# A change to a kernel

A Trainium2 kernel in Tile. Each change is traced through the code before it is run; then its result is given, and at the end why.

## The inputs

The reference program's inputs, by name, type and shape:

~~~text
L0_attn_a_x: float32 [4, 512, 128]
L0_attn_a_q_w: float32 [16, 64, 128]
L0_attn_a_q_b: float32 [16, 1, 64]
L0_attn_a_k_w: float32 [16, 64, 128]
L0_attn_a_k_b: float32 [16, 1, 64]
L0_attn_a_v_w: float32 [16, 64, 128]
L0_attn_a_v_b: float32 [16, 1, 64]
L0_attn_a_l_w: float32 [128, 1024]
L0_attn_a_l_b: float32 [1, 128]
L0_attn_b_w_attn: float32 [384, 128]
L0_attn_b_w_proj: float32 [128, 128]
L0_ffn_Wr: float32 [128, 16]
L0_ffn_Wg: float32 [16, 128, 64]
L0_ffn_Wu: float32 [16, 128, 64]
L0_ffn_Wd: float32 [16, 64, 128]
L0_ffn_Sg: float32 [128, 128]
L0_ffn_Su: float32 [128, 128]
L0_ffn_Sd: float32 [128, 128]
L1_attn_a_slope_rate: float32 [8, 1, 1]
L1_attn_a_qkvu_w: float32 [512, 128]
L1_attn_a_qkvu_b: float32 [512]
L1_attn_a_out_w: float32 [128, 128]
L1_attn_a_out_b: float32 [128]
L1_attn_a_theta: float32 [8, 1, 16]
L1_attn_b_w_norm_in: float32 [128]
L1_attn_b_w_norm_out: float32 [128]
L1_attn_b_router_w1: float32 [128, 64]
L1_attn_b_router_w2: float32 [64, 3]
L1_attn_b_router_b2: float32 [3]
L1_attn_b_ttt_w1: float32 [128, 32]
L1_attn_b_ttt_b1: float32 [32]
L1_attn_b_ttt_w2: float32 [32, 32]
L1_attn_b_ttt_b2: float32 [32]
L1_attn_b_lambdas: float32 [8]
L1_attn_b_slr_wq1: float32 [128, 32]
L1_attn_b_slr_wq2: float32 [128, 32]
L1_attn_b_slr_wk1: float32 [128, 32]
L1_attn_b_slr_wk2: float32 [128, 32]
L1_attn_b_slr_wv: float32 [128, 32]
L1_attn_b_slr_wo: float32 [32, 128]
L1_attn_b_slr_lam: float32 []
L1_attn_b_landmarks: float32 [64, 128]
L1_attn_b_mix_w: float32 [256, 128]
L1_attn_b_bus_compress: float32 [128, 128]
L1_attn_b_bus_expand: float32 [128, 128]
L1_attn_b_bus_publish: float32 [128, 128]
L1_ffn_W1: float32 [512, 128]
L1_ffn_b1: float32 [512]
L1_ffn_W2: float32 [128, 512]
L1_ffn_b2: float32 [128]
L2_attn_a_Wq: float32 [128, 128]
L2_attn_a_bq: float32 [128]
L2_attn_a_Wk: float32 [128, 128]
L2_attn_a_bk: float32 [128]
L2_attn_a_Wv: float32 [128, 128]
L2_attn_a_bv: float32 [128]
L2_attn_a_Wo: float32 [128, 128]
L2_attn_a_bo: float32 [128]
L2_attn_a_beta: float32 [1]
L2_attn_b_in_proj_w: float32 [512, 128]
L2_attn_b_conv_w: float32 [256, 4]
L2_attn_b_conv_b: float32 [256]
L2_attn_b_x_proj_w: float32 [96, 256]
L2_attn_b_dt_proj_w: float32 [256, 64]
L2_attn_b_dt_proj_b: float32 [256]
L2_attn_b_A_log: float32 [256, 16]
L2_attn_b_D: float32 [256]
L2_attn_b_out_proj_w: float32 [128, 256]
L2_ffn_gate_w: float32 [8, 128]
L2_ffn_gate_b: float32 [8]
L2_ffn_w1: float32 [8, 128, 176]
L2_ffn_b1: float32 [8, 176]
L2_ffn_w3: float32 [8, 128, 176]
L2_ffn_b3: float32 [8, 176]
L2_ffn_w2: float32 [8, 176, 128]
L2_ffn_b2: float32 [8, 128]
L2_ffn_sw1: float32 [128, 176]
L2_ffn_sb1: float32 [176]
L2_ffn_sw3: float32 [128, 176]
L2_ffn_sb3: float32 [176]
L2_ffn_sw2: float32 [176, 128]
L2_ffn_sb2: float32 [128]
L3_attn_a_qkv_w: float32 [128, 384]
L3_attn_a_qkv_b: float32 [384]
L3_attn_a_out_w: float32 [128, 128]
L3_attn_a_out_b: float32 [128]
L3_attn_b_in_proj_w: float32 [128, 512]
L3_attn_b_conv_w: float32 [256, 1, 4]
L3_attn_b_conv_b: float32 [256]
L3_attn_b_x_proj_w: float32 [256, 96]
L3_attn_b_dt_proj_w: float32 [64, 256]
L3_attn_b_dt_proj_b: float32 [256]
L3_attn_b_A_log: float32 [256, 16]
L3_attn_b_D_param: float32 [256]
L3_attn_b_out_proj_w: float32 [256, 128]
L3_ffn_wf: float32 [128, 128]
L3_ffn_uf: float32 [128, 128]
L3_ffn_bf: float32 [128]
L3_ffn_wi: float32 [128, 128]
L3_ffn_ui: float32 [128, 128]
L3_ffn_bi: float32 [128]
L3_ffn_wc: float32 [128, 128]
L3_ffn_uc: float32 [128, 128]
L3_ffn_bc: float32 [128]
L3_ffn_wo: float32 [128, 128]
L3_ffn_uo: float32 [128, 128]
L3_ffn_bo: float32 [128]
L3_ffn_in_c: float32 [128]
~~~

## The kernel

This version passes the check below. Parts that the changes do not touch are left out, as marked.

~~~python
from contextlib import ExitStack
import numpy as np
import concourse.bacc as bacc
import concourse.bass as bass
import concourse.tile as tile
from concourse import mybir
from concourse.bass_utils import run_bass_kernel_spmd
from concourse.masks import make_identity
F32 = mybir.dt.float32
AF = mybir.ActivationFunctionType
ALU = mybir.AluOpType
AX = mybir.AxisListType
PSUM = bass.MemoryType.PSUM
DRAM = bass.MemoryType.DRAM
P = 128
B, S, D = 4, 512, 128
NT = B * S
# ... lines 18 to 208 left out
class Net:
    def __init__(self, ctx, tc, pk, dram):
# ... lines 211 to 219 left out
        self.xT = cp.tile([P, NT], F32, name="xT")
        self.final = self.ahead = False
        self.extra = ()
        x_in = dram["x"].rearrange("b (j p) d -> p (b j) d", p=P)
        for b in range(B):
            nc.sync.dma_start(self.x[:, CB * b : CB * b + CB], x_in[:, CB * b : CB * b + CB])
        self.w, self.dram = {}, dram
# ... lines 227 to 242 left out
        for n, v in (("1e-5", 1e-5), ("1e-6", 1e-6), ("f32", 1.1920929e-07)):
            self.eps[n] = cp.tile([P, 1], F32, name="eps" + n.replace("-", "_"))
            nc.gpsimd.memset(self.eps[n], v)
        self.primed = cp.tile([P, 1], F32, name="primed")
    def load(self, pool, *groups):
        for g in groups:
            a = self.dram["w_" + g]
            self.w[g] = pool.tile([P, a.shape[1]], F32, name="w_" + g)
            self.nc.sync.dma_start(self.w[g], a)
    def load_rows(self, pool, part):
        a = self.dram[part]
# ... lines 254 to 266 left out
    def mm(self, out, lhsT, rhs, start=True, stop=True, pin=False):
        i = self.nc.tensor.matmul(out, lhsT, rhs, start=start, stop=stop)
        if pin:
            self.tc.keep_in_program_order(i)
    def tr(self, out, in_, pin=True):
# ... lines 272 to 277 left out
    def transposed(self, pp, tag, outT, tok, pin=False):
        ps = pp.tile([P, CB, P], F32, tag=tag, name="ps_tr")
        for j in range(CB):
            self.tr(ps[:, j], tok[:, j], pin)
        i = self.nc.scalar.copy(outT, ps.rearrange("p j t -> p (j t)"))
# ... lines 283 to 301 left out
    def centred(self, b, keep=lambda i: i):
        for c in range(CB * b, CB * b + CB):
            i = self.nc.vector.tensor_scalar(
# ... lines 305 to 308 left out
                ALU.subtract,
# ... lines 310 to 334 left out
    def bias_x(self, b, bias):
        xb = self.x[:, CB * b : CB * b + CB]
        bb = self.row(bias).unsqueeze(1).to_broadcast([P, CB, D])
        self.nc.gpsimd.tensor_tensor(xb, xb, bb, ALU.add)
    def add_to_x(self, b, ps, keep=lambda i: i):
        xb = self.x[:, CB * b : CB * b + CB]
        keep(self.nc.vector.tensor_tensor(xb, xb, ps, ALU.add))
        self.moments(b, keep)
    def top2(self, sp, p, probs, n):
# ... lines 344 to 348 left out
        for _ in range(2):
# ... lines 350 to 360 left out
    def softmax_tok(self, sp, logits, n):
# ... lines 362 to 366 left out
        nc.vector.tensor_tensor(e, logits, m.unsqueeze(2).to_broadcast(shape), ALU.subtract)
# ... lines 368 to 373 left out
    def L0a(self):
# ... lines 375 to 380 left out
        ):
# ... lines 382 to 387 left out
            def query(m):
                b, pr = divmod(m, 8)
                ps = pp.tile([P, S], F32, tag="mm", name="ps_q")
# ... lines 391 to 393 left out
            def key(m):
                b, pr = divmod(m, 8)
                ps = pp.tile([P, S], F32, tag="mm", name="ps_k")
# ... lines 397 to 399 left out
            def value(b, c):
                if c == 0:
                    v[b] = rp.tile([P, CB, 1024], F32, tag="v", name="v", bufs=2)
                j, h = divmod(c, 2)
                hs = slice(h * 512, h * 512 + 512)
                at = b * S + j * P
                ps = pp.tile([P, S], F32, tag="mm", name="ps_v")
                self.mm(ps, xT[:, at : at + P], vw[:, hs], pin=True)
                nc.vector.tensor_tensor(v[b][:, j, hs], ps, vb[:, hs], ALU.add)
            def scores(n):
                m, j = divmod(n, CB)
# ... lines 411 to 427 left out
                if j == CB - 1:
                    b, pr = divmod(m, 8)
# ... lines 430 to 437 left out
            def sums(n):
                m, j = divmod(n, CB)
# ... lines 440 to 457 left out
                po = pp.tile([P, D], F32, tag="mm", name="ps_o")
# ... lines 459 to 492 left out
    def experts(
        self, pools, NH, last, weighed, n, wide, gates, hidden, w2, rest, bias=False
    ):
        nc, tc = self.nc, self.tc
        sp, rp, pp, dp = pools
# ... lines 498 to 504 left out
        dram = dp.tile([n, NT], F32, name="dram")
        hc, po, wt = {}, {}, {}
        plan = Plan()
        def turn(b):
            bs = slice(b * S, b * S + S)
            self.transposed(pp, "u", cwT[:, bs], cw[:, CB * b : CB * b + CB], pin=True)
            nc.sync.dma_start(dram[:, bs], cwT[off : off + n, bs])
        def fetch(b, k):
            f0, f1 = 4 * k * P, min(4 * k + 4, weighed) * P
            wt[b, k] = rp.tile([P, 4, S], F32, name="wt", bufs=2 if bias else 3)
            while f0 < f1:
                e, r = f0 // wide, f0 // P
                to = min((e + 1) * wide, (r + 1) * P)
                nc.sync.dma_start(
                    wt[b, k][f0 % P : f0 % P + to - f0, r - 4 * k],
                    dram[e : e + 1, b * S : b * S + S].to_broadcast([to - f0, S]),
# ... lines 521 to 534 left out
                po[b] = pp.tile([P, CB, D], F32, tag="mm", name="ps_o")
# ... lines 536 to 557 left out
        for b in range(B):
            at = max(NH * b - 9, 2)
            if b > 0:
                plan.at(at, gates, b, cw[:, CB * b : CB * b + CB, off : off + n])
# ... lines 562 to 566 left out
        gates(0, cw[:, :CB, off : off + n])
        for m in range(NH * B + 4):
            if m < NH * B:
                b, k = divmod(m, NH)
# ... lines 571 to 576 left out
    def L0f(self):
        nc, tc = self.nc, self.tc
        with (
# ... lines 580 to 582 left out
            tc.tile_pool(name="l0f_d", bufs=1, space=DRAM) as dp,
        ):
            xT, rest = self.norm(pp)
            wg, wu, wd = self.W("f0_Wg"), self.W("f0_Wu"), self.W("f0_Wd")
            def gates(b, cw):
# ... lines 588 to 594 left out
            def hidden(b, m, hc):
                xb, cs = xT[:, b * S : b * S + S], slice(m * P, m * P + P)
                pg = pp.tile([P, S], F32, tag="mm", name="ps_g")
                self.mm(pg, wg[:, cs], xb, pin=True)
                pu = pp.tile([P, S], F32, tag="u", name="ps_u")
                self.mm(pu, wu[:, cs], xb, pin=True)
                sg = rp.tile([P, S], F32, name="sg")
                nc.scalar.activation(sg, pg, AF.Silu)
                nc.vector.tensor_tensor(hc[:, m], sg, pu, ALU.mult)
            self.experts((sp, rp, pp, dp), 9, P, 8, 16, 64, gates, hidden, wd, rest)
    def L0b(self):
# ... lines 606 to 609 left out
        with ExitStack() as es:
# ... lines 611 to 616 left out
            def bank(name, shape=(P, S)):
                return pp.tile(list(shape), F32, tag="mm", name=name)
# ... lines 619 to 655 left out
            steps = [(b, g, j) for b in range(B) for g in range(4) for j in (3, 2, 1, 0)]
            imp, ez = {}, {}
            def weights(n):
                b, g, j = steps[n]
                w = (j + 1) * P
                sc = [bank("ps_s") for _ in range(4)]
# ... lines 662 to 695 left out
            def importance(n):
                b, g, j = steps[n]
# ... lines 698 to 710 left out
            def choose(half):
# ... lines 712 to 721 left out
                for _ in range((DROP + 7) // 8):
                    yield
# ... lines 724 to 757 left out
            for g in range(4):
                project_q(0, g, bank("ps_qk"))
                project_k(0, g, bank("ps_qk"))
                for h, f in enumerate((project_q, project_k)):
# ... lines 762 to 766 left out
            for n in range(64 + 3):
# ... lines 768 to 784 left out
                next(choice, None)
            for _ in choice:
                pass
            choice = choose(1)
            def into_q(n):
                b, g, _ = split(n)
# ... lines 791 to 798 left out
            def values(b):
# ... lines 800 to 803 left out
                nc.scalar.copy(
# ... lines 805 to 817 left out
            def gather(n):
# ... lines 819 to 830 left out
                if j == CB - 1:
                    ot = rp.tile([P, S], F32, tag="ot", name="ot", bufs=2)
                    keep(nc.scalar.copy(ot, po[g]))
                    ots[n] = ot
            def divide(n):
                b, g, _ = split(n)
# ... lines 837 to 857 left out
            def project(b):
                px = bank("ps_x", (P, CB, D))
                for j in range(CB):
                    self.mm(
                        px[:, j], oTs[b][:, j * P : j * P + P], self.W("b0_pw"), pin=True
                    )
                self.add_to_x(b, px)
# ... lines 865 to 867 left out
            for a in range(64):
# ... lines 869 to 882 left out
                if a % 16 == 15:
                    plan.at(m + 13, turn, a // 16)
                    plan.at(m + 18, project, a // 16)
            plan.at(4 * (4 - AHEAD) + 4, into_q, 3)
            for m in range(len(stream) + 20):
                plan.run(m)
                if m < len(stream):
                    f, n, i = stream[m]
                    f(n, i)
                    if f is largest and i == 3:
                        next(choice, None)
    def ahead_of_L1a(self):
# ... lines 895 to 913 left out
        def angles(g):
# ... lines 915 to 921 left out
            nc.vector.tensor_scalar(kf, kf, MAGIC, MAGIC, ALU.add, ALU.subtract)
# ... lines 923 to 961 left out
    def L1a(self):
        nc, tc = self.nc, self.tc
        with ExitStack() as es:
# ... lines 965 to 977 left out
            def features(b, n, g):
                ps = pp.tile([P, S], F32, tag="mm", name="ps_qk")
# ... lines 980 to 983 left out
                keep(nc.scalar.activation(t, ps, AF.Silu, bias=self.W(f"a1_{n}b")[:, g : g + 1]))
# ... lines 985 to 987 left out
                ps = pp.tile([P, CB, 8, 16], F32, tag="mm", name="ps_v")
# ... lines 989 to 999 left out
            def gate(b):
                u[b] = rp.tile([P, 2, S], F32, name="u")
                for g in range(2):
                    ps = pp.tile([P, S], F32, tag="mm", name="ps_u")
                    self.mm(
                        ps,
                        self.W("a1_uw")[:, g * P : g * P + P],
                        xT[:, b * S : b * S + S],
                        pin=True,
                    )
                    keep(
                        nc.scalar.activation(
                            u[b][:, g], ps, AF.Identity, bias=self.W("a1_ub")[:, g : g + 1]
                        )
                    )
            def keys(b):
                kt[b] = rp.tile([P, 2, CB, P], F32, name="kt", bufs=1)
                for g in range(2):
                    ps = pp.tile([P, CB, P], F32, tag="mm", name="ps_tb")
                    for j in range(CB):
                        self.tr(ps[:, j], qk["k", g, b][:, j * P : j * P + P])
                    keep(nc.scalar.copy(kt[b][:, g], ps))
            def products(b):
                ps_st[b] = pp.tile([P, 2, CB, 4, 16], F32, tag="mm", name="ps_st")
# ... lines 1024 to 1059 left out
            def within(b, g):
                sc = [pp.tile([P, 2, S], F32, tag="sc", name="ps_s") for _ in range(2)]
# ... lines 1062 to 1106 left out
            def output(b):
                pm = pp.tile([P, CB], F32, tag="mm", name="ps_m")
# ... lines 1109 to 1124 left out
                px = pp.tile([P, CB, D], F32, tag="mm", name="ps_x")
# ... lines 1126 to 1136 left out
                xb = self.x[:, CB * b : CB * b + CB]
                for j in range(CB):
                    nc.vector.scalar_tensor_tensor(
                        xb[:, j], px[:, j], rs[:, j : j + 1], xb[:, j], ALU.mult, ALU.add
# ... lines 1141 to 1143 left out
            self.prime(AF.Silu)
# ... lines 1145 to 1149 left out
            gate(0)
            turned(1)
            turned(2)
            for b in range(B):
# ... lines 1154 to 1163 left out
                if b == 0:
                    self.normed(B - 1, B)
                    self.prime(AF.Silu)
# ... lines 1167 to 1171 left out
                if b + 1 < B:
# ... lines 1173 to 1175 left out
                    gate(b + 1)
# ... lines 1177 to 1181 left out
                    self.ternary(f"w{b + 1}", pp.tile([P, 1], F32, tag="mm", name="ps_w"))
# ... lines 1183 to 1186 left out
    def ternary(self, n, ps):
        nc = self.nc
        w, t, h = self.W("f1_" + n), self.tern[:, :512], self.tern[:, 512:]
        nc.vector.tensor_reduce(h, w, AX.X, ALU.add, apply_absolute_value=True)
        self.mm(ps, self.ones, h, pin=True)
# ... lines 1192 to 1194 left out
        nc.vector.scalar_tensor_tensor(w, w, h, t, ALU.is_gt, ALU.subtract)
    def L1f(self):
        nc, tc = self.nc, self.tc
        w1, w2 = self.W("f1_w1"), self.W("f1_w2")
# ... lines 1199 to 1202 left out
        ):
            xT, rest = self.norm(pp, self.there)
            for b in range(B):
                self.bias_x(b, "f1_b2")
                h = rp.tile([P, 4, S], F32, name="h")
                for m in range(4):
                    ps = pp.tile([P, S], F32, tag="mm", name="ps_h")
                    self.mm(ps, w1[:, m * P : m * P + P], xT[:, b * S : b * S + S])
# ... lines 1211 to 1229 left out
        nc.vector.tensor_reduce(m, ps, AX.X, ALU.max, negate=True)
        nc.vector.tensor_scalar(m, m, scale, None, ALU.mult)
        nc.scalar.activation(out, ps, AF.Exp, bias=m, scale=scale, accum_out=z)
        nc.vector.reciprocal(z, z)
        nc.vector.tensor_scalar(out, out, z, None, ALU.mult)
    def L1b(self):
# ... lines 1236 to 1241 left out
        ):
            def bank(name, shape, tag="mm", bufs=2):
                return pp.tile(shape, F32, tag=tag, name=name, bufs=bufs)
# ... lines 1245 to 1256 left out
            def centred(out, b, k, eng):
                for c in range(CB * b, CB * b + CB):
                    i = eng.tensor_scalar(
# ... lines 1260 to 1263 left out
                        ALU.subtract,
# ... lines 1265 to 1285 left out
            q, k, v, ema, a, aT, cT, mixed, y, t = ({} for _ in range(10))
            def project(b):
                bs = slice(b * S, b * S + S)
                ps = bank("ps_q", [64, S])
                self.mm(ps, self.W("b1_q"), xT[:, bs], pin=True)
                q[b] = rp.tile([64, S], F32, name="q")
                nc.scalar.mul(q[b], ps, SC)
                ps = bank("ps_k", [64, S])
                self.mm(ps, self.W("b1_k"), xT[:, bs], pin=True)
                k[b] = rp.tile([64, S], F32, name="k")
                nc.vector.tensor_copy(k[b], ps)
# ... lines 1297 to 1309 left out
            def score(n):
                b, j = divmod(n, CB)
# ... lines 1312 to 1329 left out
                nc.vector.scalar_tensor_tensor(
                    a[n], ps[:, 0], z[:, 0:1], e, ALU.mult, ALU.subtract
                )
            def turn_scores(n):
                b, j = divmod(n, CB)
# ... lines 1335 to 1339 left out
                nc.scalar.copy(aT[b][:, :, j * P : j * P + P], ps)
            def context(b):
# ... lines 1342 to 1345 left out
                nc.scalar.copy(cT[b], ps)
# ... lines 1347 to 1357 left out
            def out(b):
# ... lines 1359 to 1369 left out
                nc.scalar.copy(y[b], ps)
# ... lines 1371 to 1373 left out
            def finish(b0):
                m2 = ms[:, CB * b0 : CB * b0 + 2 * CB]
                self.rsqrt(m2, m2, "f32", scale=1.0 / D)
                for b in (b0, b0 + 1):
# ... lines 1378 to 1399 left out
                    xb = self.x[:, CB * b : CB * b + CB]
                    nc.gpsimd.tensor_tensor(xb, xb, y[b], ALU.add)
# ... lines 1402 to 1455 left out
            for b in range(B):
                if b + 1 < B:
                    plan.at(CB * b + 2, project, b + 1)
# ... lines 1459 to 1467 left out
            project(0)
# ... lines 1469 to 1484 left out
            for b in range(B):
# ... lines 1486 to 1489 left out
                xb = self.x[:, CB * b : CB * b + CB]
                nc.vector.scalar_tensor_tensor(
                    xb, ps.unsqueeze(1).to_broadcast([P, CB, D]), 0.1, xb, ALU.mult, ALU.add
                )
                self.moments(b)
    def L2a(self):
# ... lines 1496 to 1501 left out
        ):
            def bank(name, tag, bufs=1, shape=(P, S)):
                return pp.tile(list(shape), F32, tag=tag, name=name, bufs=bufs)
# ... lines 1505 to 1510 left out
            for m, n in enumerate("qk"):
                nc.gpsimd.tensor_tensor(
                    wd[:, m], self.W(f"a2_{n}ow"), self.W(f"a2_{n}w"), ALU.subtract
                )
                nc.vector.tensor_tensor(
                    bd[:, m, 0:1], self.W(f"a2_{n}ob"), self.W(f"a2_{n}b"), ALU.subtract
# ... lines 1517 to 1534 left out
            def project(b):
                xb = xT[:, b * S : b * S + S]
                for m, n in enumerate("qk"):
                    ps = bank("ps_d", "mm", 2)
                    self.mm(ps, wd[:, m], xb, pin=True)
                    for o in range(2):
                        t = rp.tile([P, S], F32, tag=f"{n}{o}", name="p" + n)
                        nc.scalar.activation(
                            t, ps, AF.Sigmoid, bias=bd[:, m, o : o + 1], scale=be[:, o : o + 1]
                        )
                        a[n, o, b] = t
                ps = bank("ps_v", "mm", 2)
                self.mm(ps, self.W("a2_vw"), xb, pin=True)
                a["v", b] = rp.tile([P, S], F32, name="v")
                nc.scalar.activation(a["v", b], ps, AF.Identity, bias=self.W("a2_vb"))
# ... lines 1550 to 1577 left out
            def divide(b):
# ... lines 1579 to 1584 left out
                nc.scalar.copy(r, ps[:, :, :H])
# ... lines 1586 to 1591 left out
            project(0)
            rest()
            past(0)
            project(1)
            for b in range(B):
# ... lines 1597 to 1600 left out
                if b + 2 < B:
                    project(b + 2)
                divide(b)
                output(b)
    def L2f(self):
        nc, tc = self.nc, self.tc
        NH = 13
        with (
# ... lines 1609 to 1611 left out
            tc.tile_pool(name="l2f_d", bufs=1, space=DRAM) as dp,
        ):
            xT, rest = self.norm(pp)
            w1, w3, w2 = self.W("f2_w1"), self.W("f2_w3"), self.W("f2_w2")
            b1, b3 = self.W("f2_b1"), self.W("f2_b3")
            def gates(b, cw):
# ... lines 1618 to 1627 left out
            def hidden(b, m, hc):
                n = P if m < NH - 1 else 48
                xb, cs = xT[:, b * S : b * S + S], slice(m * P, m * P + n)
                p1 = pp.tile([P, S], F32, tag="mm", name="ps_1")
                self.mm(p1[:n], w1[:, cs], xb, pin=True)
                p3 = pp.tile([P, S], F32, tag="u", name="ps_3")
                self.mm(p3[:n], w3[:, cs], xb, pin=True)
# ... lines 1635 to 1639 left out
                nc.scalar.activation(hc[:n, m], t[:n], AF.Silu)
            f = self.follow
            if f:
                def bank(name):
                    return pp.tile([P, S], F32, tag="u", name=name)
                self.extra = tuple(
                    (at, f[n], *a, bank)
                    for at, n, *a in (
# ... lines 1648 to 1656 left out
                        (32, "br"),
                        (33, "exps"),
                        (34, "cr"),
# ... lines 1660 to 1662 left out
                        (40, "gate", 0),
                        (41, "gate", 1),
# ... lines 1665 to 1670 left out
            self.experts(
                (sp, rp, pp, dp), NH, 48, 11, 8, 176, gates, hidden, w2, rest, bias=True
            )
    def mamba_ahead(self, g, spare):
# ... lines 1675 to 1677 left out
        dp = self.m0.enter_context(tc.tile_pool(name=g + "_d0", bufs=1, space=DRAM))
        w = {n: self.W(f"{g}_{n}") for n in ("in", "cb", "xp", "dw", "db", "al", "d", "ow")}
        m = self.m = {"w": w, "sets": {}}
        ident, xT = self.ident, self.xT
# ... lines 1682 to 1689 left out
        dram = m["dram"] = {0: dp.tile([P, 2, S], F32, name="dram0")}
        u, sz, dl, du, br, cr = m["sets"][0]
        xd = sz[:64, 0]
        if spare:
            e, ln = (
                self.xn[:, n : n + 8].rearrange("p (c j) d -> p c (j d)", c=2) for n in (0, 8)
            )
            wl = sz
        else:
            m["sets"][1] = self.mamba_set(sp, 1)
            e0, w0, l0, e1 = (m["sets"][1][i][:, c] for i in range(2) for c in range(2))
            e, wl, ln = (e0, e1), (w0, sz[:, 0]), (l0, sz[:, 1])
# ... lines 1702 to 1734 left out
        def conv(c, bank):
            ps = bank("ps_x")
            self.mamba_conv(ps, wc, 0, c)
            keep(nc.scalar.activation(u[:, c], ps, AF.Silu, bias=w["cb"][:, c : c + 1]))
        def gate(c, bank):
            ps = bank("ps_z")
            self.mm(ps, w["in"][:, 256 + c * P : 256 + c * P + P], xT[:, :S], pin=True)
            keep(nc.scalar.activation(sz[:, c], ps, AF.Silu))
        def project(out, at, n, copy, bank):
            ps = bank("ps_d")
            for c in range(2):
                self.mm(
                    ps[:n],
                    w["xp"][:, c * 320 + at : c * 320 + at + n],
                    u[:, c],
                    start=c == 0,
                    stop=c == 1,
                    pin=True,
                )
            keep(copy(out, ps[:n]))
        def step(c, bank):
# ... lines 1756 to 1758 left out
            keep(nc.vector.tensor_scalar(dl[:, c], ps, db, 0.0, ALU.add, ALU.max))
# ... lines 1760 to 1764 left out
        def exps(bank):
            keep(nc.scalar.activation(e, e, AF.Exp, scale=-1.0))
            self.prime(AF.Silu)
        def log(e, wl, ln, by_act=False):
# ... lines 1769 to 1772 left out
            keep(nc.scalar.activation(ln, e, AF.Ln, bias=ones[:, 0:1]))
            keep(nc.vector.scalar_tensor_tensor(wl, wl, 1.0, e, ALU.subtract, ALU.subtract))
        def logs(bank):
            log(e, wl, ln)
            self.prime(AF.Silu)
        def rest(c, bank):
            l, v = half(ln, c), half(wl, c)
            for o, x, y, op in (
                (l, l, v, ALU.subtract),
                (dl[:, c], dl[:, c], l, ALU.add),
                (du[:, c], dl[:, c], u[:, c], ALU.mult),
            ):
                keep((nc.gpsimd if c else nc.vector).tensor_tensor(o, x, y, op))
            nc.sync.dma_start(dram[0][:, c], dl[:, c])
        copy = nc.vector.tensor_copy
        return {
            "rates": rates,
            "constants": constants,
            "norm": norm,
            "turn": turn,
            "conv": conv,
            "gate": gate,
            "xd": lambda bank: project(xd, 0, 64, copy, bank),
            "br": lambda bank: project(br, 64, P, copy, bank),
            "cr": lambda bank: project(cr, 192, P, copy, bank),
            "step": step,
            "exps": exps,
            "logs": logs,
            "log": lambda c, bank: log(e[c], wl[c], ln[c], by_act=c == 1),
            "rest": rest,
        }
    def mamba_set(self, sp, k):
        return [
            sp.tile([P, 2, S] if n in ("u", "sz", "dl", "du") else [P, S], F32, name=f"{n}{k}")
            for n in ("u", "sz", "dl", "du", "br", "cr")
        ]
    def mamba_turn(self, b, bank):
        ps = bank("ps_tr").rearrange("p (j t) -> p j t", j=CB)
        for j in range(CB):
            self.tr(ps[:, j], self.xn[:, CB * b + j])
        i = self.nc.scalar.copy(
            self.xT[:, b * S : b * S + S], ps.rearrange("p j t -> p (j t)")
        )
        self.tc.keep_in_program_order(i)
    def mamba_conv(self, ps, wc, b, c, taps=(3, 2, 1, 0)):
        for i in taps:
            self.mm(
                ps[:, 3 - i :],
                wc[:, i, c * P : c * P + P],
                self.xT[:, b * S : b * S + S - 3 + i],
                start=i == 3,
                stop=i == 0,
                pin=True,
            )
    def mamba(self, g):
        nc, tc = self.nc, self.tc
        LAG, SPREAD, AHEAD, FETCH = 4, 2, 3, 5
        with ExitStack() as es:
            sp = es.enter_context(tc.tile_pool(name=g + "_s", bufs=1))
            rp = es.enter_context(tc.tile_pool(name=g + "_r", bufs=2))
            pp = es.enter_context(tc.tile_pool(name=g + "_p", bufs=1, space=PSUM))
            dp = es.enter_context(tc.tile_pool(name=g + "_d", bufs=2, space=DRAM))
            keep = tc.keep_in_program_order
            m0 = self.m
            w, am, wc, dram = m0["w"], m0["am"], m0["wc"], m0["dram"]
            spread, gather, skip, ones = (m0[n] for n in ("spread", "gather", "skip", "ones"))
            xT = self.xT
            sets = m0["sets"]
            if 1 not in sets:
                sets[1] = self.mamba_set(sp, 1)
            def bank(name):
                return pp.tile([P, S], F32, tag="mm", name=name)
            def prepare(b):
                u, sz, dl, du, br, cr = sets[b % 2]
                xb = b * S
                raw = rp.tile([P, 2, S], F32, tag="t", name="raw")
                for c in range(2):
                    ps = bank("ps_x")
                    self.mamba_conv(ps, wc, b, c, (3, 2))
                    yield
                    self.mamba_conv(ps, wc, b, c, (1, 0))
                    nc.scalar.activation(
# ... lines 1855 to 1878 stand in the diff
                    ps = bank("ps_d")
                    for c in range(2):
                        self.mm(
                            ps[:n],
                            w["xp"][:, c * 320 + at : c * 320 + at + n],
                            u[:, c],
                            start=c == 0,
                            stop=c == 1,
                            pin=True,
                        )
# ... lines 1889 to 1894 stand in the diff
                    self.xn[:, n : n + 8].rearrange("p (c j) d -> p c (j d)", c=2) for n in (0, 8)
                )
                for c in range(2):
                    db = w["db"][:, c : c + 1]
                    ps = bank("ps_dt")
                    self.mm(ps, w["dw"][:, c * P : c * P + P], xd, pin=True)
                    nc.scalar.activation(dl[:, c], ps, AF.Relu, bias=db)
                    nc.scalar.activation(e[:, c], ps, AF.Abs, bias=db)
                nc.scalar.activation(e, e, AF.Exp, scale=-1.0)
# ... lines 1904 to 1925 stand in the diff
            ring = [sp.tile([P, 2, S], F32, name=f"da{n}") for n in range(6)]
            for t in ring:
                nc.gpsimd.memset(t[:, 1, 0:1], 0.0)
            da = {n: ring[n % 6] for n in range(16 * B)}
            def place(n):
                b, k = divmod(n, 16)
                c, k = divmod(k, 8)
                i, h = divmod(k, 2)
                return b, c, i, h
            def fetch(n):
                b, c, i, h = place(n)
                for t in range(2):
                    m = 4 * (2 * t + h) + i
                    nc.sync.dma_start(
                        da[n][:, t, t:],
                        dram[b][8 * m : 8 * m + 8, c, t:].unsqueeze(0).to_broadcast([16, 8, S - t]),
                    )
            def decay(n):
                b, c, i, h = place(n)
                for t in range(2):
                    at = 16 * c + 4 * (2 * t + h) + i
                    src = da[n][:, t]
                    if n < SPREAD:
                        r = slice(64 * t, 64 * t + 64)
                        src = pp.tile([P, S], F32, tag="y", name="ps_dl") if t else bank("ps_dl")
                        self.mm(src, spread[r, 4 * h + i], sets[0][2][r, c], pin=True)
                    keep(
                        nc.scalar.activation(
                            da[n][:, t, t:], src[:, t:], AF.Exp, scale=am[:, at : at + 1]
                        )
                    )
            def gain(n):
                b, c, i, h = place(n)
                dx[n] = pp.tile([P, 2, S], F32, tag="du", name="ps_du", bufs=3)
                for t in range(2):
                    r = slice(64 * t, 64 * t + 64)
                    self.mm(dx[n][:, t], spread[r, 4 * h + i], sets[b % 2][3][r, c], pin=True)
            def product(n):
                br = sets[n // 16 % 2][4].unsqueeze(1).to_broadcast([P, 2, S])
                keep(nc.vector.tensor_tensor(dx[n], dx[n], br, ALU.mult))
            def scan(n):
                hc[n] = rp.tile([P, 2, S], F32, name="hc", bufs=7)
                h, a, x = (t.rearrange("p t s -> p (t s)") for t in (hc[n], da[n], dx[n]))
                keep(nc.vector.tensor_tensor_scan(h, a, x, 0.0, ALU.mult, ALU.add))
                cr = sets[n // 16 % 2][5].unsqueeze(1).to_broadcast([P, 2, S])
                if n == 16 * B - 1:
                    keep(nc.vector.tensor_tensor(hc[n], hc[n], cr, ALU.mult))
                else:
                    nc.gpsimd.tensor_tensor(hc[n], hc[n], cr, ALU.mult)
            def read(n):
                b, c, i, _ = place(n)
                if n % 8 == 0:
                    yp[c] = pp.tile([P, S], F32, tag="y", name="ps_y")
                    self.mm(yp[c], skip[:, c], sets[b % 2][0][:, c], stop=False, pin=True)
                    if c == 0:
                        y[b] = rp.tile([P, 2, S], F32, name="y")
                for h in range(2):
                    for t in range(2):
                        r = 32 * (2 * t + h)
                        self.mm(
                            yp[c][r : r + 32],
                            gather[:, i],
                            hc[n + h][:, t],
                            start=False,
                            stop=i == 3,
                            pin=True,
                        )
            def gated(b, c):
                keep(nc.vector.tensor_tensor(y[b][:, c], yp[c], sets[b % 2][1][:, c], ALU.mult))
            def output(b):
                ps = bank("ps_o").rearrange("p (j d) -> p j d", j=CB)
                for j in range(CB):
                    for c in range(2):
                        self.mm(
                            ps[:, j],
                            y[b][:, c, j * P : j * P + P],
                            w["ow"][:, c * D : c * D + D],
                            start=c == 0,
                            stop=c == 1,
                            pin=True,
                        )
                self.add_to_x(b, ps, keep)
            if g == "L2b":
                self.roots(B - 1, B, keep)
            self.prime(AF.Exp)
            gain(0)
            decay(0)
            gain(1)
            product(0)
            if g == "L2b":
                self.centred(B - 1, keep)
            decay(1)
            for n in range(SPREAD, FETCH):
                fetch(n)
            decay(2)
# ... lines 2021 to 2026 stand in the diff
                if n + 1 < 16 * B:
                    product(n + 1)
                if n < 16 * B:
                    scan(n)
                if n + 2 < 16 * B:
# ... lines 2032 to 2041 stand in the diff
                    read(m)
                    if m % 8 == 6:
                        last = m == 16 * B - 2
                        plan.at(n if last else n + 1, gated, m // 16, m // 8 % 2)
                        if m % 16 == 14:
                            plan.at(n if last else n + 4, output, m // 16)
                plan.run(n)
        self.m0.close()
    def L2b(self):
        self.mamba("L2b")
    def L3a(self):
        nc, tc = self.nc, self.tc
        H = S // 2
        with ExitStack() as es:
            sp = es.enter_context(tc.tile_pool(name="l3a_s", bufs=1))
            pp = es.enter_context(tc.tile_pool(name="l3a_p", bufs=2, space=PSUM))
            keep = tc.keep_in_program_order
            tri = sp.tile([P, P], F32, name="tri3")
            nc.gpsimd.memset(tri, 1.0)
            nc.gpsimd.affine_select(
                out=tri,
                in_=tri,
                compare_op=ALU.is_ge,
                fill=0.0,
                base=0,
                pattern=[[1, P]],
                channel_multiplier=-1,
            )
            tri8 = tri.unsqueeze(1).to_broadcast([P, 8, P])
            ident = self.ident
            head = sp.tile([P, 64], F32, name="head")
            nc.gpsimd.memset(head, 0.0)
            nc.vector.tensor_reduce(
                head[:, :16], ident.rearrange("p (g e) -> p g e", e=8), AX.X, ALU.add
            )
            same = sp.tile([P, 16, 8], F32, name="same")
            nc.vector.tensor_copy(same, head[:, :16].unsqueeze(2).to_broadcast([P, 16, 8]))
            same = same.rearrange("p g e -> p (g e)")
            ith = sp.tile([P, 4], F32, name="ith")
            nc.vector.tensor_reduce(
                ith, head[:, :16].rearrange("p (r i) -> p i r", i=4), AX.X, ALU.add
            )
            back = sp.tile([P, 16, 8], F32, name="back")
            for t in range(2):
                nc.vector.tensor_copy(
                    back[64 * t : 64 * t + 64],
                    ident[64 * t : 64 * t + 64, 64 * t : 64 * t + 16]
                    .unsqueeze(2)
                    .to_broadcast([64, 16, 8]),
                )
            back = back.rearrange("p h e -> p (h e)")
            rp = es.enter_context(tc.tile_pool(name="l3a_r", bufs=2))
            vm = [
                [sp.tile([P, CB, 4, 4, 8], F32, name=f"vm{n}{i}") for i in range(4)]
                for n in range(2)
            ]
            for t in vm[0] + vm[1]:
                nc.gpsimd.memset(t, 0.0)
            xT = self.xT
            vb = self.row("a3_vb").unsqueeze(1).to_broadcast([P, CB, D])
            bias = self.W("a3_b")
            one = self.ones[:, 0:1].to_broadcast([P, S])
            f, ex, v, km, em, wt, kc, r, rz, pv, po, ps = ({} for _ in range(12))
            def bank(name, shape, tag="mm", bufs=2):
                return pp.tile(list(shape), F32, tag=tag, name=name, bufs=bufs)
            def turned(b):
                self.transposed(
                    pp, "mm", xT[:, b * S : b * S + S], self.xn[:, CB * b : CB * b + CB], pin=True
                )
            def feature(b, n):
                p = bank("ps_f", (P, S))
                self.mm(p, self.W("a3_w")[:, n * P : n * P + P], xT[:, b * S : b * S + S], pin=True)
                f[b, n] = rp.tile([P, S], F32, tag=f"f{n}", name="f", bufs=3 - n)
                ex[n] = rp.tile([P, S], F32, name="ex")
                bn = bias[:, n : n + 1]
                keep(nc.scalar.activation(ex[n], p, AF.Exp, bias=bn))
                keep(nc.scalar.activation(f[b, n], p, AF.Relu, bias=bn))
            def elu(b, n):
                keep(
                    nc.vector.scalar_tensor_tensor(
# ... lines 2122 to 2140 left out
            def turn_keys(b):
# ... lines 2142 to 2145 left out
                keep(nc.scalar.copy(wt["k", b], p))
# ... lines 2147 to 2169 left out
            def scores(b, i):
                sc = [bank("ps_s", (P, 2, CB, P), "sc") for _ in range(2)]
# ... lines 2172 to 2179 left out
            def masked(b, i):
                for t in (1, 0):
# ... lines 2182 to 2184 left out
                    if i > 0 and t == 1:
                        keep(nc.scalar.copy(e8, s8))
# ... lines 2187 to 2221 left out
            def divide(b):
                r[b] = rp.tile([P, S], F32, name="r")
                for t in range(2):
# ... lines 2225 to 2227 left out
                    keep(nc.scalar.copy(r[b][:, t * H : t * H + H], p[:, :H]))
# ... lines 2229 to 2309 left out
    def L3f(self):
# ... lines 2311 to 2316 left out
        ):
            xT, f = self.xT, self.follow
            bo = self.W("f3_bo")
            ps, gates, po, h = {}, {}, {}, {}
            def bank(name):
                return pp.tile([P, S], F32, tag="mm", name=name)
# ... lines 2323 to 2330 left out
            def states(b):
                for n in "icf":
                    self.mm(ps[n, b], self.W("f3_u" + n), c, start=False, pin=True)
                    t = gates[n] = rp.tile([P, S], F32, tag="g" + n, name="gate")
                    fn = AF.Tanh if n == "c" else AF.Sigmoid
                    keep(nc.scalar.activation(t, ps[n, b], fn, bias=self.W("f3_b" + n)))
                    if n == "c":
                        keep(nc.vector.tensor_tensor(t, t, gates["i"], ALU.mult))
                keep(nc.vector.tensor_tensor(gates["f"], gates["f"], c, ALU.mult))
                keep(nc.vector.tensor_tensor(c, gates["f"], gates["c"], ALU.add))
# ... lines 2341 to 2394 left out
            if f:
                self.prime(AF.Silu)
# ... lines 2397 to 2405 left out
                f["br"](bank)
                f["rest"](0, bank)
                self.prime(AF.Exp)
                f["cr"](bank)
                self.centred(3, keep)
                f["turn"](1, bank)
                self.late = (
# ... lines 2413 to 2417 left out
                    (5, f["gate"], 0),
                    (6, f["gate"], 1),
# ... lines 2420 to 2426 left out
def kernel(**inputs):
# ... lines 2428 to 2430 left out
    dram = {
# ... lines 2432 to 2435 left out
    with tile.TileContext(nc) as tc, ExitStack() as ctx:
        net = Net(ctx, tc, pk, dram)
        for b in range(B):
            net.moments(b)
        for i, s in enumerate(STAGES):
# ... lines 2441 to 2467 left out
~~~

## The check

Each version is built for the chip and then run in the instruction-level simulator with its race detector on. The run must end, and the outputs must be finite and agree with the reference within bounds. A version can fail by a data race, a semaphore race, a deadlock, NaN or inf, wrong values, a read of memory that it has not written, or a refusal by the build. The simulator fills memory that was never written with NaN and refuses most reads of bytes that still belong to an earlier tile. Tile gives a tile its slot at its first write; tiles of one tag take their slots in the order in which the code first writes them, while other ready work may be reordered; a deadlock over slots is found when the kernel is built. The race detector takes semaphore waits and drains, with what follows from them, as order. Queue order serves between TensorE's matmuls and transposes, except in the row-tile case below; on another engine it does not order a compute instruction's write after an earlier compute instruction's read, whatever the distance. It also counts as data races, when nothing orders them, two engines on one PSUM bank and 32-partition quadrant, reads included; two matmuls from different row tiles of one tiling mode into one bank and quadrant; and two Pool instructions in which different Q7 cores both read or both write the same 16 partitions, the cores being counted from each operand's start partition. A wait on an engine's compute instruction covers its earlier compute instructions. Most reads of SBUF or PSUM bytes last written under another tensor's name are refused, padding included.

## Change 1, to the kernel above

~~~diff
--- before.py
+++ after.py
@@ -1855,24 +1855,18 @@
                         raw[:, c], ps, AF.Identity, bias=w["cb"][:, c : c + 1]
                     )
                     yield
-                def gate():
-                    raw = rp.tile([P, 2, S], F32, tag="t", name="raw")
-                    for c in range(2):
-                        ps = bank("ps_z")
-                        self.mm(
-                            ps,
-                            w["in"][:, 256 + c * P : 256 + c * P + P],
-                            xT[:, xb : xb + S],
-                            pin=True,
-                        )
-                        nc.scalar.copy(raw[:, c], ps)
-                        if c == 0:
-                            yield
-                    nc.scalar.activation(sz, raw, AF.Silu)
-                    yield
+                z = rp.tile([P, 2, S], F32, tag="t", name="z")
+                def gate(c):
+                    ps = bank("ps_z")
+                    self.mm(
+                        ps,
+                        w["in"][:, 256 + c * P : 256 + c * P + P],
+                        xT[:, xb : xb + S],
+                        pin=True,
+                    )
+                    nc.scalar.copy(z[:, c], ps)
                 nc.scalar.activation(u, raw, AF.Silu)
-                gates = gate()
-                next(gates)
+                gate(0)
                 yield
                 xd = rp.tile([64, S], F32, name="xd", bufs=1)
                 def project(out, at, n):
@@ -1889,6 +1883,8 @@
                     nc.scalar.copy(out, ps[:n])
                 project(xd, 0, 64)
                 yield
+                project(br, 64, P)
+                yield
                 dram[b] = dp.tile([P, 2, S], F32, name="dram")
                 e = rp.tile([P, 2, S], F32, tag="t", name="e")
                 w1, ln = (
@@ -1904,22 +1900,26 @@
                 nc.scalar.activation(w1, e, AF.Identity, bias=ones[:, 0:1])
                 nc.scalar.activation(ln, w1, AF.Ln)
                 nc.scalar.activation(w1, w1, AF.Identity, bias=ones[:, 1:2])
+                yield
+                steps = (
+                    (w1, w1, e, ALU.subtract),
+                    (ln, ln, w1, ALU.subtract),
+                    (dl, dl, ln, ALU.add),
+                )
                 for c in range(2):
-                    for o, x, y, op in (
-                        (w1, w1, e, ALU.subtract),
-                        (ln, ln, w1, ALU.subtract),
-                        (dl, dl, ln, ALU.add),
-                        (du, dl, u, ALU.mult),
-                    ):
+                    for k, (o, x, y, op) in enumerate(steps):
                         nc.gpsimd.tensor_tensor(o[:, c], x[:, c], y[:, c], op)
-                    nc.sync.dma_start(dram[b][:, c], dl[:, c])
-                yield
-                yield
-                project(br, 64, P)
-                yield
-                project(cr, 192, P)
-                yield
-                for _ in gates:
+                        if k == 2:
+                            nc.sync.dma_start(dram[b][:, c], dl[:, c])
+                        if (c, k) == (0, 1):
+                            project(cr, 192, P)
+                        if (c, k) == (0, 2):
+                            gate(1)
+                        if (c, k) == (1, 0):
+                            nc.scalar.activation(sz, z, AF.Silu)
+                        yield
+                for c in range(2):
+                    nc.gpsimd.tensor_tensor(du[:, c], dl[:, c], u[:, c], ALU.mult)
                     yield
             plan = Plan()
             dx, hc, yp, y = {}, {}, {}, {}
@@ -2021,6 +2021,7 @@
             for at, f, *a in self.late:
                 plan.at(at, f, *a, bank)
             ahead = prepare(1)
+            pace = {0: 2, 1: 0, 2: 2, 4: 2, 6: 2}
             for n in range(16 * B + 10):
                 if n + FETCH < 16 * B:
                     fetch(n + FETCH)
@@ -2032,10 +2033,10 @@
                     gain(n + 2)
                 if n + AHEAD < 16 * B:
                     decay(n + AHEAD)
-                b, k = divmod(n + 2, 16)
+                b, k = divmod(n + 4, 16)
                 if k == 0 and 1 < b + 1 < B:
                     ahead = prepare(b + 1)
-                if n >= 1:
+                for _ in range(pace.get(n, 1)):
                     next(ahead, None)
                 m = n - 1 - LAG
                 if n % 2 == 1 and 0 <= m < 16 * B:
~~~

### Trace

1. Hunks in order.
 - Hunk 1 (1855): the `gate` generator becomes a function `gate(c)`. A tile `z`, tag "t", takes the place of the second `raw`, and `gate(0)` is called straight after `u`. Bank "mm", tag "t".
 - Hunk 2 (1889): `project(br, 64, P)` moves up, directly after `project(xd, ...)`, with its own yield.
 - Hunk 3 (1904): the Pool operations are split, one `(c, k)` step per yield. `project(cr)`, `gate(1)` and the Silu into `sz` are woven between them. The two `du` products come last, each with a yield. Touches `xn` (`w1`, `ln`), `dl`, `du`, `cr`, `sz`, `dram[b]`.
 - Hunk 4 (2021): a dict `pace`.
 - Hunk 5 (2032): `prepare(b + 1)` is created at `n + 4` rather than `n + 2`, and `pace.get(n, 1)` calls of `next` replace the one call from n = 1 on.

2. Tag "t" in `rp` (bufs=2). First writes run `raw`, `z`, `e`, so `raw` takes slot 0, `z` slot 1, and `e` slot 0 again. Does `e` wait for something later than itself? The last reader of `raw` is `nc.scalar.activation(u, raw, AF.Silu)`, earlier in the code than `e`. The next batch's `raw` takes the slot of `z` or of `e`, whose last readers (for `z`, `nc.scalar.activation(sz, z, AF.Silu)`) are emitted long before the next generator starts. No cycle here.

3. Bank "mm". The pool `pp` has bufs=1, with "du" at three tiles of two banks (6), "y" one bank and "mm" one bank: 8 banks of 2 KiB, unchanged. The accumulation of `ps_x` spans a yield, between `(3, 2)` and `(1, 0)`. Can another "mm" tile be first written in that gap, with pinned TensorE order, and so close a cycle? For batch 1, `pace` puts trips 1 and 2 both in n = 0, and trips 3 and 4 both in n = 2, so no `plan.run` falls between them. For batch 2 the trips fall at n = 12, 13, 14, 15. `output(0)` is planned from m = 14, n = 19, at 23. `gated` at 12 takes no bank, and `decay` uses `bank` only for `n < SPREAD`. For batch 3 the trips are at 28 to 31 and `output(1)` is at 39. The printed lines show no "mm" tile in a gap. The unseen part of `self.late` is not printed.

4. Yields of one `prepare`, counted on the new lines.
 - Trips 1 to 4: the conv, two per `c`.
 - Trip 5: `u` and `gate(0)`.
 - Trip 6: `xd`.
 - Trip 7: `br`.
 - Trip 8: `dram[b]`, `e`, `dl`, `w1`, `ln`, then the new yield.
 - Trips 9 to 14: the six steps. `cr` is in 10, `dl` and its DMA for c = 0 plus `gate(1)` in 11, `sz` in 12, and the DMA for c = 1 in 14.
 - Trip 15: `du[:, 0]`.
 - Trip 16: `du[:, 1]`.
 So the sixteenth `next` is the one that emits the last product.

5. Is the early start safe for the old contents of the set? Batch 2 writes `sets[0]`, with trip t at n = 11 + t.
 - `u` is written at 16; its last old read is the skip matmul of `read(8)` at n = 13.
 - `br` at 18; `product(15)` at n = 14.
 - `cr` at 21; `scan(15)` at n = 15.
 - `sz` at 23; `gated(0, 1)` at n = 20.
 - `du` at 26 and 27; `gain(15)` at n = 13.
 All old reads precede in code order, so Tile orders them.

6. Are the new contents there in time for batch 2? `fetch(32)` is issued at n = 27 and reads `dram[2]` c = 0, written at 22; c = 1 is written at 25 and first fetched at 35. `gain(32)` at n = 30 follows `du` at 26. `product(32)` at n = 31 follows `br`. The generator lives from n = 12 to n = 27 inclusive, sixteen calls, before `prepare(3)` replaces it at n = 28. All sixteen trips run. For batch 3 the last replacement is not repeated, because `b + 1 < B` fails at n = 44, and n = 28 to 43 already gives sixteen.

7. Does batch 1 also get sixteen calls? `ahead = prepare(1)` stands just before the loop, with no call between. By n the calls are: 0:2, 1:0, 2:2, 3:1, 4:2, 5:1, 6:2, 7:1, 8:1, 9:1, 10:1, 11:1. The running total is 2, 2, 4, 5, 7, 8, 10, 11, 12, 13, 14, 15. At n = 12, `divmod(16, 16)` is (1, 0), and `1 < 2 < 4` holds. So `ahead = prepare(b + 1)` rebinds the name before `for _ in range(pace.get(n, 1))` runs. The call at n = 12 goes to `prepare(2)`. Batch 1 receives fifteen calls and stops at the yield after `du[:, 0]`; its sixteenth part, `nc.gpsimd.tensor_tensor(du[:, 1], dl[:, 1], u[:, 1], ALU.mult)`, is never emitted.

8. Could other lines fill `sets[1][3][:, 1]`? In `mamba_ahead` without `spare`, `sets[1]` is scratch only for indices 0 and 1, which are `u` and `sz`; index 3 is `du`. No printed line in `mamba` other than the `du` products of `prepare` writes it, and `prepare(3)` does so only at n = 43. The old code needed eleven calls and had thirteen (n = 1 to 13), so it had no such shortage.

9. Who reads it? `gain(24)` runs at n = 22: b = 1, k = 8, so c = 1. Its matmul takes `sets[b % 2][3][r, c]`, that is `du[:, 1]` of set 1, 512 columns on partitions 0-63 and 64-127. The tile has its slot from the write of `du[:, 0]`, but these bytes were never written under this name. They are either never-written memory, which the simulator fills with NaN, or bytes of an earlier stage's tile, whose read is refused. Many stages used SBUF before this one, and either case is the same illegal read. It happens on every schedule.

10. Remaining place: `w1` and `ln` alias `xn[:, 0:8]` and `xn[:, 8:16]`, first overwritten by trip 8, now at n = 5 rather than n = 7. A turn of batch 2 or 3 planned later would transpose overwritten data; the entries of `self.late` that decide it are left out. This stays open and would come second at most.

11. Weighing. The shortage of one call for batch 1 follows from printed numbers alone, fifteen against sixteen, and is certain. The `xn` question is only possible. The forecast is that the run stops at the matmul of `gain(24)` in the first mamba stage, reading `du[:, 1]` of set 1, which was not written. If those bytes happened to be untouched memory, it would be the same illegal read.

Verdict before the run: it reads memory that it has not written, or goes out of bounds (chance of passing: 3 in 100).

### Result

The version read memory that it had not written, or went out of bounds.

~~~text
RuntimeError: Attempt to read data for sbuf tensor du1_11533 (id: 1382) accessed memory that's potentially conflicting with
  - cwT_10447 (line 504, 
~~~

## Trying a fix

Step 7 found it, with steps 8 and 9 for the reader. The tensor `du1` in the message is `sets[1][3]`; `cwT` from line 504 is the earlier tensor whose bytes conflict. The message is cut after that line number. `pace` must supply batch 1's sixteenth call before n = 12.

~~~diff
--- before.py
+++ after.py
@@ -2022,5 +2022,5 @@
                 plan.at(at, f, *a, bank)
             ahead = prepare(1)
-            pace = {0: 2, 1: 0, 2: 2, 4: 2, 6: 2}
+            pace = {0: 2, 1: 0, 2: 2, 4: 2, 6: 2, 11: 2}
             for n in range(16 * B + 10):
                 if n + FETCH < 16 * B:
~~~

Calls for batch 1 now total sixteen at n = 11, so both `du` products stand before `gain(16)` at n = 14 and `gain(24)` at n = 22. The added trip takes no PSUM or new tile, and every earlier trip keeps its place. The open risk is step 10: trip 8 overwrites `xn` at n = 5, and a left-out `self.late` entry may still read it. The old version already overwrote it at n = 7, which leaves a narrow window, so passing is likelier. Chance of passing: 80 in 100.

The patched version passed the check.

The run confirms that `11: 2` gives batch 1 its sixteenth call in time; the patched version was not run on a chip. The patch cures the fault: the missing product is now emitted, and no order is added beyond what that product needs. Every hunk of the change stays, and no earlier trip moves. The first `xn` write stays at n = 5, and the pass shows no failure from it. No other place needs mending.

## Why change 1 failed

The rule comes from the check: most reads of SBUF or PSUM bytes last written under another tensor's name are refused. By the way Python runs a generator, its last write exists only if enough calls reach it before its name is rebound. Before the change, `prepare` needed eleven calls and had thirteen, n = 1 to 13.

By the code's own logic a chip's result would be wrong too: `gain(24)` to `gain(31)` would feed stale data into the scan (not run).

The trace in hindsight. Step 7 decided it, with the running total 15 against the sixteen of step 4; both recount correctly, and step 9 names the right tensor and first read. The message settles step 9's alternative: the bytes belonged to an earlier tile. Step 10's doubt about `xn` rested on the left-out entries of `self.late`. The patched version has the same write at n = 5, since `11: 2` changes nothing before n = 11, and it passes, so the doubt did not fail this check. The left-out part of `self.late` in step 3 is covered by the same pass. That `gain(24)` belongs to the first mamba stage, in step 11, is not shown in the printed lines.

To carry over. When work in a generator is split over more yields, or its caller's pacing is changed, count the `next` calls each generator gets before its name is rebound or its caller's loop ends, leaving out the trip of rebinding when the rebinding stands before that trip's `next`, against the calls needed to reach its last write.
